# Finer-grained handoffs and a reordered tail: split FFN product signals, final projection and output store in halves, last FFN block moved ahead of the linear-attention work

A Trainium2 kernel in raw Bass, reviewed for correctness before it was run.

## The reference

~~~python
import numpy as np
import jax
import jax.numpy as jnp
def _softmax(x, axis=-1):
    return jax.nn.softmax(x, axis=axis)
def _gelu(x):
    return jax.nn.gelu(x, approximate=True)
def _silu(x):
    return jax.nn.silu(x)
def _sigmoid(x):
    return jax.nn.sigmoid(x)
def _layernorm(x, axis=-1, eps=1e-05):
    m = jnp.mean(x, axis=axis, keepdims=True)
    v = jnp.var(x, axis=axis, keepdims=True)
    return (x - m) / jnp.sqrt(v + eps)
def _scatter_add(tgt, idx, src, axis=0):
    return tgt.at[idx].add(src)
def _segment_sum(src, seg, n):
    return jax.ops.segment_sum(src, seg, n)
kernel_name = 'mk_cond_seq_d2_seqx_r8_58cd03'
def setup_inputs(seed: int=0):
    np.random.seed(seed)
    _w = jnp.asarray
    def _rec_inputs():
        import jax
        import jax.numpy as jnp
        _rk = jax.random.key(seed)
        x = -0.0002928 + 1 * jax.random.normal(jax.random.fold_in(_rk, 1), (2, 512, 128), jnp.float32)
        _lenS = 512 - jax.random.randint(jax.random.fold_in(_rk, 7), (2,), 0, max(1, 512 // 4) + 1, jnp.int32)
        _lenS2 = 512 - jax.random.randint(jax.random.fold_in(_rk, 8), (2,), 0, max(1, 512 // 4) + 1, jnp.int32)
        cond_1024 = 0.0061147 + 1.02565 * jax.random.normal(jax.random.fold_in(_rk, 11), (2, 128), jnp.float32)
        return (x, cond_1024)
    x, cond_1024 = _rec_inputs()
    def _L0_cond_setup():
        import jax, jax.numpy as jnp
        import numpy as np
        B, S, D, H, F = (4, 128, 128, 16, 512)
        EPS = 1e-06
        NEG = -1000000000.0
        def _mat(k, m, n):
            return jax.random.normal(k, (m, n), dtype=jnp.float32) / np.sqrt(m)
        def _ln(x, g, b):
            mu = jnp.mean(x, -1, keepdims=True)
            var = jnp.var(x, -1, keepdims=True)
            return (x - mu) * jax.lax.rsqrt(var + EPS) * g + b
        def _mha(x, wq, wk, wv, wo, bias):
            b, s, dm = x.shape
            dh = dm // H
            q = (x @ wq).reshape(b, s, H, dh)
            k = (x @ wk).reshape(b, s, H, dh)
            v = (x @ wv).reshape(b, s, H, dh)
            scores = jnp.einsum('bqhd,bkhd->bhqk', q, k) / np.sqrt(dh) + bias
            a = jax.nn.softmax(scores, axis=-1)
            o = jnp.einsum('bhqk,bkhd->bqhd', a, v).reshape(b, s, dm)
            return o @ wo
        def _biases(s):
            idx = jnp.arange(s)
            dist = jnp.abs(idx[:, None] - idx[None, :]).astype(jnp.float32)
            grid_bias = -dist
            reg_bias = jnp.where(dist <= 1, 0.0, NEG)
            ent_bias = jnp.where(idx[:, None] // 2 == idx[None, :] // 2, 0.0, NEG)
            sem_bias = jnp.zeros((s, s), jnp.float32)
            return (grid_bias, reg_bias, ent_bias, sem_bias)
        key = jax.random.key(seed)
        ks = jax.random.split(key, 32)
        d = {'x': jax.random.normal(ks[0], (B, S, D), dtype=jnp.float32), 't_emb': jax.random.normal(ks[1], (B, D), dtype=jnp.float32), 'ln1_g': jnp.ones((D,), jnp.float32), 'ln1_b': jnp.zeros((D,), jnp.float32), 'ln2_g': jnp.ones((D,), jnp.float32), 'ln2_b': jnp.zeros((D,), jnp.float32), 'ada_w': _mat(ks[2], D, 6 * D), 'ada_b': jnp.zeros((6 * D,), jnp.float32), 'fus_wg': _mat(ks[3], 4 * D, 4), 'fus_bg': jnp.zeros((4,), jnp.float32), 'fus_wo': _mat(ks[4], D, D), 'ffn_w1': _mat(ks[5], D, F), 'ffn_w2': _mat(ks[6], F, D), 'ffn_w3': _mat(ks[7], D, F)}
        i = 8
        for p in ('grid', 'reg', 'ent', 'sem'):
            for w in ('wq', 'wk', 'wv', 'wo'):
                d[f'{p}_{w}'] = _mat(ks[i], D, D)
                i += 1
        return d
    _L0_cond_all = _L0_cond_setup()
    _L0_cond_in = {k: v for k, v in _L0_cond_all.items() if k in ('ln1_g', 'ln1_b', 'ln2_g', 'ln2_b', 'ada_w', 'ada_b', 'grid_wq', 'grid_wk', 'grid_wv', 'grid_wo', 'reg_wq', 'reg_wk', 'reg_wv', 'reg_wo', 'ent_wq', 'ent_wk', 'ent_wv', 'ent_wo', 'sem_wq', 'sem_wk', 'sem_wv', 'sem_wo', 'fus_wg', 'fus_bg', 'fus_wo', 'ffn_w1', 'ffn_w2', 'ffn_w3')}
    del _L0_cond_all
    def _L1_cond_setup():
        import jax, jax.numpy as jnp
        import numpy as np
        H = 16
        EPS = 1e-05
        def layer_norm(x, g, b):
            mu = jnp.mean(x, axis=-1, keepdims=True)
            var = jnp.var(x, axis=-1, keepdims=True)
            return (x - mu) * jax.lax.rsqrt(var + EPS) * g + b
        key = jax.random.key(seed)
        ks = jax.random.split(key, 8)
        B, T, D, TE = (4, 512, 128, 128)
        s = 0.02
        return {'x': jax.random.normal(ks[0], (B, T, D), jnp.float32), 'emb': jax.random.normal(ks[1], (B, 1, TE), jnp.float32), 'gate_msa': jax.random.normal(ks[2], (B, 1, D), jnp.float32), 'norm_g': jnp.ones((D,), jnp.float32), 'norm_b': jnp.zeros((D,), jnp.float32), 'Wq': jax.random.normal(ks[3], (D, D), jnp.float32) * s, 'bq': jnp.zeros((D,), jnp.float32), 'Wk': jax.random.normal(ks[4], (D, D), jnp.float32) * s, 'bk': jnp.zeros((D,), jnp.float32), 'Wv': jax.random.normal(ks[5], (D, D), jnp.float32) * s, 'bv': jnp.zeros((D,), jnp.float32), 'emb_W': jax.random.normal(ks[6], (TE, 2 * D), jnp.float32) * s, 'emb_b': jnp.zeros((2 * D,), jnp.float32), 'sn_g': jnp.ones((D,), jnp.float32), 'sn_b': jnp.zeros((D,), jnp.float32), 'out_W': jax.random.normal(ks[7], (D, D), jnp.float32) * s, 'out_b': jnp.zeros((D,), jnp.float32)}
    _L1_cond_all = _L1_cond_setup()
    _L1_cond_in = {k: v for k, v in _L1_cond_all.items() if k in ('norm_g', 'norm_b', 'Wq', 'bq', 'Wk', 'bk', 'Wv', 'bv', 'emb_W', 'emb_b', 'sn_g', 'sn_b', 'out_W', 'out_b')}
    del _L1_cond_all
    return {'x': x, 'cond_1024': cond_1024, 'L0_cond_ln1_g': _L0_cond_in['ln1_g'], 'L0_cond_ln1_b': _L0_cond_in['ln1_b'], 'L0_cond_ln2_g': _L0_cond_in['ln2_g'], 'L0_cond_ln2_b': _L0_cond_in['ln2_b'], 'L0_cond_ada_w': _L0_cond_in['ada_w'], 'L0_cond_ada_b': _L0_cond_in['ada_b'], 'L0_cond_grid_wq': _L0_cond_in['grid_wq'], 'L0_cond_grid_wk': _L0_cond_in['grid_wk'], 'L0_cond_grid_wv': _L0_cond_in['grid_wv'], 'L0_cond_grid_wo': _L0_cond_in['grid_wo'], 'L0_cond_reg_wq': _L0_cond_in['reg_wq'], 'L0_cond_reg_wk': _L0_cond_in['reg_wk'], 'L0_cond_reg_wv': _L0_cond_in['reg_wv'], 'L0_cond_reg_wo': _L0_cond_in['reg_wo'], 'L0_cond_ent_wq': _L0_cond_in['ent_wq'], 'L0_cond_ent_wk': _L0_cond_in['ent_wk'], 'L0_cond_ent_wv': _L0_cond_in['ent_wv'], 'L0_cond_ent_wo': _L0_cond_in['ent_wo'], 'L0_cond_sem_wq': _L0_cond_in['sem_wq'], 'L0_cond_sem_wk': _L0_cond_in['sem_wk'], 'L0_cond_sem_wv': _L0_cond_in['sem_wv'], 'L0_cond_sem_wo': _L0_cond_in['sem_wo'], 'L0_cond_fus_wg': _L0_cond_in['fus_wg'], 'L0_cond_fus_bg': _L0_cond_in['fus_bg'], 'L0_cond_fus_wo': _L0_cond_in['fus_wo'], 'L0_cond_ffn_w1': _L0_cond_in['ffn_w1'], 'L0_cond_ffn_w2': _L0_cond_in['ffn_w2'], 'L0_cond_ffn_w3': _L0_cond_in['ffn_w3'], 'L1_cond_norm_g': _L1_cond_in['norm_g'], 'L1_cond_norm_b': _L1_cond_in['norm_b'], 'L1_cond_Wq': _L1_cond_in['Wq'], 'L1_cond_bq': _L1_cond_in['bq'], 'L1_cond_Wk': _L1_cond_in['Wk'], 'L1_cond_bk': _L1_cond_in['bk'], 'L1_cond_Wv': _L1_cond_in['Wv'], 'L1_cond_bv': _L1_cond_in['bv'], 'L1_cond_emb_W': _L1_cond_in['emb_W'], 'L1_cond_emb_b': _L1_cond_in['emb_b'], 'L1_cond_sn_g': _L1_cond_in['sn_g'], 'L1_cond_sn_b': _L1_cond_in['sn_b'], 'L1_cond_out_W': _L1_cond_in['out_W'], 'L1_cond_out_b': _L1_cond_in['out_b']}
def reference(x, cond_1024, L0_cond_ln1_g, L0_cond_ln1_b, L0_cond_ln2_g, L0_cond_ln2_b, L0_cond_ada_w, L0_cond_ada_b, L0_cond_grid_wq, L0_cond_grid_wk, L0_cond_grid_wv, L0_cond_grid_wo, L0_cond_reg_wq, L0_cond_reg_wk, L0_cond_reg_wv, L0_cond_reg_wo, L0_cond_ent_wq, L0_cond_ent_wk, L0_cond_ent_wv, L0_cond_ent_wo, L0_cond_sem_wq, L0_cond_sem_wk, L0_cond_sem_wv, L0_cond_sem_wo, L0_cond_fus_wg, L0_cond_fus_bg, L0_cond_fus_wo, L0_cond_ffn_w1, L0_cond_ffn_w2, L0_cond_ffn_w3, L1_cond_norm_g, L1_cond_norm_b, L1_cond_Wq, L1_cond_bq, L1_cond_Wk, L1_cond_bk, L1_cond_Wv, L1_cond_bv, L1_cond_emb_W, L1_cond_emb_b, L1_cond_sn_g, L1_cond_sn_b, L1_cond_out_W, L1_cond_out_b):
    import jax
    import jax.numpy as jnp
    def _L0_cond_ref(x, t_emb, ln1_g, ln1_b, ln2_g, ln2_b, ada_w, ada_b, grid_wq, grid_wk, grid_wv, grid_wo, reg_wq, reg_wk, reg_wv, reg_wo, ent_wq, ent_wk, ent_wv, ent_wo, sem_wq, sem_wk, sem_wv, sem_wo, fus_wg, fus_bg, fus_wo, ffn_w1, ffn_w2, ffn_w3):
        import jax, jax.numpy as jnp
        import numpy as np
        B, S, D, H, F = (4, 128, 128, 16, 512)
        EPS = 1e-06
        NEG = -1000000000.0
        def _mat(k, m, n):
            return jax.random.normal(k, (m, n), dtype=jnp.float32) / np.sqrt(m)
        def _ln(x, g, b):
            mu = jnp.mean(x, -1, keepdims=True)
            var = jnp.var(x, -1, keepdims=True)
            return (x - mu) * jax.lax.rsqrt(var + EPS) * g + b
        def _mha(x, wq, wk, wv, wo, bias):
            b, s, dm = x.shape
            dh = dm // H
            q = (x @ wq).reshape(b, s, H, dh)
            k = (x @ wk).reshape(b, s, H, dh)
            v = (x @ wv).reshape(b, s, H, dh)
            scores = jnp.einsum('bqhd,bkhd->bhqk', q, k) / np.sqrt(dh) + bias
            a = jax.nn.softmax(scores, axis=-1)
            o = jnp.einsum('bhqk,bkhd->bqhd', a, v).reshape(b, s, dm)
            return o @ wo
        def _biases(s):
            idx = jnp.arange(s)
            dist = jnp.abs(idx[:, None] - idx[None, :]).astype(jnp.float32)
            grid_bias = -dist
            reg_bias = jnp.where(dist <= 1, 0.0, NEG)
            ent_bias = jnp.where(idx[:, None] // 2 == idx[None, :] // 2, 0.0, NEG)
            sem_bias = jnp.zeros((s, s), jnp.float32)
            return (grid_bias, reg_bias, ent_bias, sem_bias)
        s = x.shape[1]
        gb, rb, eb, sb = _biases(s)
        ada = jax.nn.silu(t_emb) @ ada_w + ada_b
        sh_m, sc_m, g_m, sh_f, sc_f, g_f = jnp.split(ada, 6, axis=1)
        nx = _ln(x, ln1_g, ln1_b) * (1 + sc_m[:, None, :]) + sh_m[:, None, :]
        o1 = _mha(nx, grid_wq, grid_wk, grid_wv, grid_wo, gb)
        o2 = _mha(nx, reg_wq, reg_wk, reg_wv, reg_wo, rb)
        o3 = _mha(nx, ent_wq, ent_wk, ent_wv, ent_wo, eb)
        o4 = _mha(nx, sem_wq, sem_wk, sem_wv, sem_wo, sb)
        gate = jax.nn.softmax(jnp.concatenate([o1, o2, o3, o4], axis=-1) @ fus_wg + fus_bg, axis=-1)
        fused = (gate[..., 0:1] * o1 + gate[..., 1:2] * o2 + gate[..., 2:3] * o3 + gate[..., 3:4] * o4) @ fus_wo
        x = x + g_m[:, None, :] * fused
        nx2 = _ln(x, ln2_g, ln2_b) * (1 + sc_f[:, None, :]) + sh_f[:, None, :]
        ffn = jax.nn.silu(nx2 @ ffn_w1) * (nx2 @ ffn_w3) @ ffn_w2
        return x + g_f[:, None, :] * ffn
    def _L1_cond_ref(x, emb, gate_msa, norm_g, norm_b, Wq, bq, Wk, bk, Wv, bv, emb_W, emb_b, sn_g, sn_b, out_W, out_b):
        import jax, jax.numpy as jnp
        import numpy as np
        H = 16
        EPS = 1e-05
        def layer_norm(x, g, b):
            mu = jnp.mean(x, axis=-1, keepdims=True)
            var = jnp.var(x, axis=-1, keepdims=True)
            return (x - mu) * jax.lax.rsqrt(var + EPS) * g + b
        B, T, D = x.shape
        dh = D // H
        xn = layer_norm(x, norm_g, norm_b)
        q = (xn @ Wq + bq).reshape(B, T, H, dh)
        k = (xn @ Wk + bk).reshape(B, T, H, dh)
        v = (xn @ Wv + bv).reshape(B, T, H, dh)
        q = jax.nn.softmax(q, axis=-1)
        k = jax.nn.softmax(k, axis=1)
        ctx = jnp.einsum('bnhd,bnhl->bhdl', k, v)
        y = jnp.einsum('bnhd,bhdl->bnhl', q, ctx).reshape(B, T, D)
        emb_out = jax.nn.silu(emb) @ emb_W + emb_b
        scale, shift = jnp.split(emb_out, 2, axis=-1)
        h = layer_norm(y, sn_g, sn_b) * (1.0 + scale) + shift
        h = jax.nn.silu(h) @ out_W + out_b
        return x + gate_msa * h
    x = _L0_cond_ref(x, cond_1024, L0_cond_ln1_g, L0_cond_ln1_b, L0_cond_ln2_g, L0_cond_ln2_b, L0_cond_ada_w, L0_cond_ada_b, L0_cond_grid_wq, L0_cond_grid_wk, L0_cond_grid_wv, L0_cond_grid_wo, L0_cond_reg_wq, L0_cond_reg_wk, L0_cond_reg_wv, L0_cond_reg_wo, L0_cond_ent_wq, L0_cond_ent_wk, L0_cond_ent_wv, L0_cond_ent_wo, L0_cond_sem_wq, L0_cond_sem_wk, L0_cond_sem_wv, L0_cond_sem_wo, L0_cond_fus_wg, L0_cond_fus_bg, L0_cond_fus_wo, L0_cond_ffn_w1, L0_cond_ffn_w2, L0_cond_ffn_w3)
    x = _L1_cond_ref(x, cond_1024[:, None, :], cond_1024[:, None, :], L1_cond_norm_g, L1_cond_norm_b, L1_cond_Wq, L1_cond_bq, L1_cond_Wk, L1_cond_bk, L1_cond_Wv, L1_cond_bv, L1_cond_emb_W, L1_cond_emb_b, L1_cond_sn_g, L1_cond_sn_b, L1_cond_out_W, L1_cond_out_b)
    return x
_drawn_inputs = setup_inputs
def setup_inputs(seed=0):
    import zlib
    import numpy as np
    out = dict(_drawn_inputs(seed))
    spreads = {'L0_cond_ln1_g': (1.0, 0.2),
     'L0_cond_ln1_b': (0.0, 0.1),
     'L0_cond_ln2_g': (1.0, 0.2),
     'L0_cond_ln2_b': (0.0, 0.1),
     'L0_cond_ada_b': (0.0, 0.1),
     'L0_cond_fus_bg': (0.0, 0.272),
     'L1_cond_norm_g': (1.0, 0.6),
     'L1_cond_norm_b': (0.0, 0.275),
     'L1_cond_bq': (0.0, 0.8),
     'L1_cond_bk': (0.0, 0.8),
     'L1_cond_bv': (0.0, 0.1),
     'L1_cond_emb_b': (0.0, 0.424),
     'L1_cond_sn_g': (1.0, 0.6),
     'L1_cond_sn_b': (0.0, 0.783),
     'L1_cond_out_b': (0.0, 0.1)}
    factors = {'L1_cond_Wq': 8.0, 'L1_cond_Wk': 8.0, 'L1_cond_emb_W': 2.728}
    for name, (base, spread) in spreads.items():
        noise = np.random.default_rng([zlib.crc32(name.encode()), seed]).standard_normal(out[name].shape)
        drawn = base * np.exp(spread * noise) if base else spread * noise
        out[name] = jnp.asarray(drawn.astype(out[name].dtype))
    for name, factor in factors.items():
        out[name] = (out[name] * factor).astype(out[name].dtype)
    return out
~~~

## The kernel before

This version passed the check below.

Parts that the change does not touch are left out, as marked.

~~~python
from contextlib import ExitStack
import concourse.bass as bass
from concourse import mybir
F32 = mybir.dt.float32
BF16 = mybir.dt.bfloat16
ALU = mybir.AluOpType
ACT = mybir.ActivationFunctionType
AX = mybir.AxisListType
P = 128
B, S, D = 2, 512, 128
T = B * S
NT = T // P
QT = S // P
H, DH = 16, 8
G = 4
NG = H // G
F = 512
FT = F // P
SCALE = 1.0 / DH ** 0.5
TERMS = 6
DATA = TERMS * DH
MROW = 64
OUTS = 16 * 2 * 3
LOADS = 16 * (2 + 1)
ROWS = MROW + 3 * G
STEPS = 2 * B * NG
VW = 32
WARM = 20
LOOPED = STEPS // 4 - 1
C_GAIN, C_BIAS, C_NG, C_NB, C_BK, C_COND, C_ADA, C_END = 0, 3, 6, 7, 8, 9, 11, 17
A_W, A_GW, A_ID, A_HM, A_LM, A_END = 17, 17 + 768, 17 + 1024, 17 + 1152, 17 + 1280, 17 + 1304
R_G, R_BQ, R_BV, R_OB, R_COND, R_FB, R_END = 0, 256, 384, 512, 640, 896, 900
W_WO, W_FWO, W_FWG, W_W1, W_W3, W_W2, W_QV, W_K, W_OUT, W_END = (
    0, 512, 640, 656, 1168, 1680, 2192, 2448, 2576, 2704)
T_AT = (8, 11, 18, 22)
def program(nc, x, pk_a, pk_b, pk_c, rows, cst_bf, stk_c, stk_o, out):
    ctx = ExitStack()
    with ctx:
        def sb(name, shape, dt=F32):
            return ctx.enter_context(nc.sbuf_tensor(name, shape, dt))
        def sem(name):
            return ctx.enter_context(nc.semaphore(name))
        qk_dram = [[nc.dram_tensor(f"qk_{t}{s}", [B * NG, G, DH, TERMS, S], BF16).ap() for s in "kq"] for t in "gs"]
# ... lines 44 to 114 left out
        OUT_BANKS = ((0, 1, 4), (2, 3, 6), (0, 1, 4), (0, 1, 7))
        OW = D + 4
        LAST = ((0, 1, 7), (2, 3, 4))
        ps = ctx.enter_context(nc.psum_tensor("ps", [P, 8, 512], F32))
# ... lines 119 to 143 left out
        def _(sp):
            xs = x.rearrange("b (t p) d -> b p t d", p=P)
            sp.dma_start(x_sb[:, 0:QT, :], xs[0]).then_inc(sm["x0_in"], 16)
            sp.dma_start(pa[:, :], pk_a).then_inc(sm["pa_in"], 16)
            sp.dma_start(x_sb[:, QT:NT, :], xs[1]).then_inc(sm["x1_in"], 16)
            sp.dma_start(wb[:, 0:512], pk_b[:, 0:512]).then_inc(sm["wqk_in"], 16)
            sp.dma_start(rw[:, :], rows).then_inc(sm["rw_in"], 16)
            sp.dma_start(wb[:, 512:1536], pk_b[:, 512:1536]).then_inc(sm["wb_in"], 16)
            stk_r = stk[:, :, :, :, :].rearrange("r a b c d -> r (a b c d)")
            sp.dma_start(stk_r[DATA:MROW, :], stk_c).then_inc(sm["cst_in"], 16)
            sp.dma_start(stk_r[MROW:ROWS, :], stk_o).then_inc(sm["cst_in"], 16)
            sp.dma_start(cb[:, :], cst_bf).then_inc(sm["cst_in"], 16)
            sp.dma_start(wc[:, 0:W_W1], pk_c[:, 0:W_W1]).then_inc(sm["wo_in"], 16)
            sp.dma_start(wc[:, W_W1:W_END], pk_c[:, W_W1:W_END]).then_inc(sm["wc_in"], 16)
            def parts_out(i):
                b, n = i // 4, i % 4
# ... lines 160 to 162 left out
                for k, (j0, c, first) in enumerate(runs):
                    sp.wait_ge(sm[f"part{k + 1}"], i + 1)
                    src = parts_mem[:, n, first:first + (c if side else 1), b, :]
                    sp.dma_start(dst[:, j0:j0 + c, :], src if side else src.broadcast_to([P, c, S])) \
# ... lines 167 to 174 left out
            def max_rows(step, u):
                sp.wait_ge(sm["mt_evac"], step + 1)
                sp.dma_start(stk[MROW:ROWS, u, 1, :, :],
                             mrow[:, u % 2, :].unsqueeze(1).broadcast_to([3 * G, G, S])).then_inc(m_done[u], 16)
            def neighbours():
                sp.wait_ge(sm["tok_act"], 3 * NT)
                for slot, to, at, edge, tile_to, tile_at in ((0, 1, 0, 0, 1, 0), (2, 0, 1, P - 1, 0, 1)):
                    far = P - 1 - edge
                    end = (NT - 1) * (edge > 0)
                    for dst, src in ((kv[to:to + P - 1, slot], kv[at:at + P - 1, 1]),
                                     (kv[edge:edge + 1, slot, :, tile_to:tile_to + NT - 1],
                                      kv[far:far + 1, 1, :, tile_at:tile_at + NT - 1]),
                                     (kv[edge:edge + 1, slot, :, end], kv[edge:edge + 1, 1, :, end])):
                        sp.dma_start(dst, src).then_inc(sm["kv_moved"], 16)
            for i in range(3):
                parts_out(i)
            sp.wait_ge(sm["cst_in"], 48)
            sp.wait_ge(qk_out[0][0], OUTS)
            load(0, 0)
            parts_out(3)
            sp.wait_ge(qk_out[1][0], OUTS)
            load(1, 0)
            for i in range(4, 8):
                parts_out(i)
            for u in range(2, 4):
                load(u, 1)
            max_rows(0, 0)
            neighbours()
            for ty in range(2):
                sp.wait_ge(qk_out[ty][1], OUTS)
            def steps(it, last):
                for u in range(4):
                    n = 4 * it + u
                    if not (last and u == 3):
                        max_rows(n + 1, (u + 1) % 4)
                    if not last:
                        sp.wait_ge(sm["a_free"], 2 + 4 * (n + 1))
                        load(u, 2 * (it + 1) + u // 2)
            with sp.Fori(0, LOOPED) as it:
                steps(it, False)
            steps(LOOPED, True)
            for b in range(B):
                sp.wait_ge(sm["o_ready"], b + 1)
                sp.dma_start(out[b].rearrange("(t p) d -> p t d", p=P), x_sb[:, QT * b:QT * (b + 1), :]) \
                    .then_inc(sm["out_done"], 16)
            sp.wait_ge(sm["out_done"], 32)
        @block.gpsimd
        def _(gp):
            link = chainer(gp, sm["gp_chain"])
            link(gp.memset(mhalf[:, :], -0.5))
            def inv_std(k, eps, t0, t1, var, ready):
                gp.wait_ge(*var)
                link(gp.tensor_scalar(rstd[:, k, t0:t1], mv[:, k, t0:t1, 1], eps, None, ALU.add))
                gp.tensor_tensor(rstd[:, k, t0:t1], rstd[:, k, t0:t1], mhalf[:, t0:t1], ALU.pow).then_inc(ready, 1)
            for b in range(B):
                inv_std(0, 1e-6, QT * b, QT * (b + 1), (sm["var1"], b + 1), sm["rstd1"])
            gp.memset(vb[:, :, :, :, :], 1.0).then_inc(sm["ones_set"], 1)
            gp.wait_ge(sm["nx_ready"], 2)
            for par in range(2):
                gp.tensor_copy(nxs[:, :, par::2], nxb[:, :, 1 - par::2]).then_inc(sm["nxs_ready"], 1)
            l5 = ls[:, :].rearrange("p (n c) -> p n c", n=5)
            def spread_v(u, bg):
                gp.tensor_copy(vb[:, u, :, :, 0:DH].rearrange("p k h (o c) -> p o k h c", o=1),
                               vc[:, u % 2, bass.ds(bg, 1)].rearrange("p o k (h c) -> p o k h c", h=G)).then_inc(v_done[u], 1)
# ... lines 239 to 244 left out
            for n in range(5):
                ins = gp.tensor_tensor(pv[:, n], kv[:, n, 0], ql[:, 0 if n < 3 else 1], ALU.mult)
            link(ins)
            pg = prod[:, :].rearrange("p (g d) -> p g d", d=DH)
            link(gp.tensor_tensor(pg[:, :, 0:4], pg[:, :, 0:4], pg[:, :, 4:8], ALU.add))
            link(gp.tensor_tensor(pg[:, :, 0:2], pg[:, :, 0:2], pg[:, :, 2:4], ALU.add))
            link(gp.tensor_tensor(ls[:, :].unsqueeze(2), pg[:, :, 0:1], pg[:, :, 1:2], ALU.add))
            lr = ls[:, 0:3 * NT * H].rearrange("p (n h) -> p n h", h=H)
            gp.tensor_tensor(lr, lr, lmask.unsqueeze(2).broadcast_to([P, 3 * NT, H]), ALU.add).then_inc(sm["loc_scores"], 1)
            with gp.Fori(0, LOOPED) as it:
                for u in range(4):
                    gp.wait_ge(sm["a_free"], 2 + 4 * (4 * it + u + 1))
                    spread_v(u, 2 * (it + 1) + u // 2)
            gp.wait_ge(sm["loc_max"], 1)
            gp.tensor_tensor(l5[:, 0:3, :], l5[:, 0:3, :], lsm[:, 0:1, :].broadcast_to([P, 3, NT * H]), ALU.subtract)
            gp.tensor_tensor(l5[:, 3:5, :], l5[:, 3:5, :], lsm[:, 1:2, :].broadcast_to([P, 2, NT * H]), ALU.subtract) \
                .then_inc(sm["loc_soft"], 1)
            gp.wait_ge(sm["loc_exp"], 1)
            link(gp.tensor_tensor(lsm[:, :, :], l5[:, 0:4:3, :], l5[:, 1:5:3, :], ALU.add))
            gp.tensor_tensor(lsm[:, 0, :], lsm[:, 0, :], l5[:, 2, :], ALU.add).then_inc(sm["loc_sum"], 1)
            for n in range(5):
                w = ls[:, n * NT * H:(n + 1) * NT * H].unsqueeze(2).broadcast_to([P, NT * H, DH])
# ... lines 267 to 295 left out
        def _(act):
# ... lines 297 to 328 left out
            for j in range(NT, 3 * NT):
                act.wait_ge(sm["tok_mm"], j + 1)
                src = bank(2 + j % 4)
                if j < 2 * NT:
                    dst = kv[:, 1:4:2, :, j - NT, :]
                    act.activation(dst, src.rearrange("p (n a d) -> p n a d", n=2, a=2), ACT.Copy).then_inc(sm["tok_act"], 1)
                else:
                    act.activation(kv[:, 4, :, j - 2 * NT, :], src[:, 0:256].rearrange("p (a d) -> p a d", a=2), ACT.Copy) \
# ... lines 337 to 357 left out
                            act.wait_ge(sm["loc_soft"], 1)
                            act.activation(ls[:, :], ls[:, :], ACT.Exp).then_inc(sm["loc_exp"], 1)
            def gate_exp(k):
                act.wait_ge(sm["logits"], k + 1)
                act.activation(gate[:, k], gate[:, k], ACT.Exp).then_inc(sm["gate_exp"], 1)
            act.wait_ge(sm["grid1_out"], OUTS)
            act.wait_ge(sm["sem1_out"], OUTS)
            act.wait_ge(sm["primed"], 1)
            with act.Fori(0, LOOPED) as it:
                steps(it, False)
            steps(LOOPED, True)
            o_evac(STEPS)
            def nx2(b):
                act.wait_ge(sm["xT2"], b + 1)
                act.activation(nT[:, b, :], bank((5, 0)[b]), ACT.Identity, scale=ga[:, 1, b:b + 1],
                               bias=ba[:, 1, b:b + 1]).then_inc(sm["nx2"], 1)
            def h_tanh(b, f):
                n = FT * b + f
                act.wait_ge(sm["h_mm"], n + 1)
                if n >= 2:
                    act.wait_ge(sm["h_v"], n - 1)
                act.activation(th[:, n % 2], bank(2 + 2 * (n % 2)), ACT.Tanh, scale=0.5).then_inc(sm["h_tanh"], 1)
            def nx3(b):
                act.wait_ge(sm["xT3"], b + 1)
                act.activation(nT[:, b, :], bank(LAST[b][0]), ACT.Identity, scale=pa[:, C_NG:C_NG + 1],
                               bias=pa[:, C_NB:C_NB + 1]).then_inc(sm["nx3"], 1)
            def k_exp(b):
                act.wait_ge(sm["k_max"], b + 1)
                act.activation(kx[:, b, :], bank(LAST[b][2]), ACT.Exp, bias=ksm[:, b, 2:3],
                               accum_out=ksm[:, b, 3:4]).then_inc(sm["k_exp"], 1)
            def q_exp(b):
                act.wait_ge(sm["q_max"], b + 1)
                qb = q_sb[:, QT * b:QT * (b + 1), :]
                act.activation(qb, qb, ACT.Exp).then_inc(sm["q_exp"], 1)
            def k_copy(b):
                act.wait_ge(sm["kt_mm"], b + 1)
                act.activation(kt_sb[:, QT * b:QT * (b + 1), :], bank(LAST[b][2]).rearrange("p (t d) -> p t d", t=QT),
                               ACT.Copy).then_inc(sm["kt_sb"], 1)
            def q_copy(b):
                act.wait_ge(sm["qT"], b + 1)
                act.activation(qT_sb[:, b, :], bank(LAST[b][0]), ACT.Copy).then_inc(sm["qT_sb"], 1)
            def h4(b):
                act.wait_ge(sm["xT4"], b + 1)
                act.activation(hT[:, b, :], bank(LAST[b][0]), ACT.Identity, scale=ga[:, 2, b:b + 1],
                               bias=ba[:, 2, b:b + 1]).then_inc(sm["h4"], 1)
                act.wait_ge(sm["h4"], b + 1)
                act.activation(t4[:, b, :], hT[:, b, :], ACT.Tanh, scale=0.5).then_inc(sm["h4_tanh"], 1)
            def o_copy(t):
                act.wait_ge(sm["oT"], t + 1)
                act.activation(oT_sb[:, t % QT], bank(5 + t % 2 * 2).rearrange("p (i c) -> p i c", i=4), ACT.Copy) \
                    .then_inc(sm["oT_sb"], 1)
            gate_exp(0)
            o_copy(4)
            o_copy(5)
            o_copy(6)
            gate_exp(1)
            o_copy(7)
            gate_exp(2)
            nx2(0)
            h_tanh(0, 0)
            gate_exp(3)
            h_tanh(0, 1)
            h_tanh(0, 2)
            h_tanh(0, 3)
            nx2(1)
            h_tanh(1, 0)
            h_tanh(1, 1)
            nx3(0)
            h_tanh(1, 2)
            k_exp(0)
            q_exp(0)
            h_tanh(1, 3)
            k_copy(0)
            q_copy(0)
            nx3(1)
            k_exp(1)
            q_exp(1)
            h4(0)
            k_copy(1)
            q_copy(1)
            h4(1)
        @block.vector
        def _(dve):
            link = chainer(dve, sm["dve_chain"])
            def stats(k, t, src):
                link(dve.bn_stats(bst[:, t, :], src))
                return dve.bn_aggr(mv[:, k, t, :], bst[:, t, :])
            def normalise(k, t, dst, src):
                return dve.tensor_scalar(dst, src, mv[:, k, t, 0:1], rstd[:, k, t:t + 1], ALU.subtract, ALU.mult)
            dve.memset(parts_mem[:, 0, 0, 0, :], 0.0).then_inc(sm["warm_in"], 1)
            for b in range(B):
                dve.wait_ge(sm[f"x{b}_in"], 16)
                for t in range(QT * b, QT * (b + 1)):
                    ins = dve.bn_stats(bst[:, t, :], x_sb[:, t, :])
                link(ins)
                for t in range(QT * b, QT * (b + 1)):
                    ins = dve.bn_aggr(mv[:, 0, t, :], bst[:, t, :])
                ins.then_inc(sm["var1"], 1)
            dve.wait_ge(sm["tanh_c"], 1)
            link(dve.scalar_tensor_tensor(sil[:, 1, :], sil[:, 0, :], 1.0, pa[:, C_COND:C_COND + B], ALU.add, ALU.mult))
            dve.tensor_scalar(sil[:, 2, :], sil[:, 1, :], 0.5, None, ALU.mult).then_inc(sm["siluT"], 1)
            dve.wait_ge(sm["siluT"], 1)
            dve.tensor_copy(silb[:, :, :], sil[:, 2, :].unsqueeze(2).broadcast_to([P, B, P])).then_inc(sm["silb_ready"], 1)
            for b in range(B):
                dve.wait_ge(sm["var1"], b + 1)
                dve.wait_ge(sm["rstd1"], b + 1)
                for t in range(QT * b, QT * (b + 1)):
                    normalise(0, t, xh1[:, t, :], x_sb[:, t, :]).then_inc(sm["xh1_ready"], 1)
            dve.wait_ge(sm["ada_mm"], 1)
            link(dve.tensor_tensor(ada[:, :, :], bank(2)[:, 0:12].rearrange("p (j b) -> p j b", b=B),
# ... lines 468 to 471 left out
            link(dve.scalar_tensor_tensor(ba[:, :, :], sc, 1.0,
                                          pa[:, C_BIAS:C_BIAS + 3].unsqueeze(2).broadcast_to([P, 3, B]), ALU.add, ALU.mult))
            dve.tensor_tensor(ba[:, :, :], ba[:, :, :], ada[:, 3:6, :], ALU.add).then_inc(sm["ga_ready"], 1)
            dve.wait_ge(sm["gr_mm"], 1)
            dve.wait_ge(sm["rw_in"], 16)
            link(dve.tensor_tensor(gr[:, :, :], bank(3).rearrange("p (b c) -> p b c", b=B),
                                   rw[:, R_G:R_G + 256].unsqueeze(1).broadcast_to([P, B, 256]), ALU.add))
            dve.tensor_scalar(gr[:, :, D:2 * D], gr[:, :, D:2 * D], 0.5, None, ALU.mult).then_inc(sm["gr_ready"], 1)
            for i in range(9):
                if i < 8:
# ... lines 482 to 485 left out
                    dve.scalar_tensor_tensor(resid[i % 3], bank(4 + n), SCALE if n % 2 else 1.0, parts_mem[:, n, 0, b, :],
                                             ALU.mult, ALU.subtract).then_inc(sm["resid1"], 1)
                if i >= 1:
                    b, n = (i - 1) // 4, (i - 1) % 4
# ... lines 490 to 518 left out
            def o_norm(n, ty, slot):
# ... lines 520 to 522 left out
                inv = orec[:, :].rearrange("p (q h) -> p q h", q=QT).unsqueeze(3).broadcast_to([P, QT, G, DH])
                dve.tensor_tensor(dst, t4d[:, :, :, 0:DH], inv, ALU.mult).then_inc(sm["o_norm"], 1)
            def fold():
                dve.wait_ge(sm["fold_mm"], 1)
# ... lines 527 to 580 left out
            def x1_pair(k):
# ... lines 582 to 586 left out
                for m in range(8):
# ... lines 588 to 591 left out
                    src = bank(OUT_BANKS[k][j])[:, OW * i:OW * i + D] if i < 3 else \
                        bank(OUT_BANKS[k][2])[:, OW * j:OW * j + D]
                    dve.scalar_tensor_tensor(x_sb[:, t, :], src, g[:, j, i:i + 1], x_sb[:, t, :], ALU.mult, ALU.add) \
                        .then_inc(sm["x1_step"], 1)
            def norm_stats(k, b, src, ready, done=0):
# ... lines 597 to 602 left out
            def xhat(k, b, src, var, inv, ready):
                dve.wait_ge(inv, b + 1)
                dve.wait_ge(var, b + 1)
                for t in range(QT):
                    normalise(k, QT * b + t, xh[:, QT * b + t, :], src[:, t, :]).then_inc(ready, 1)
            def tiles(b):
                return x_sb[:, QT * b:QT * (b + 1), :]
            def early_stats2(b):
                dve.wait_ge(sm["x1_step"], 16 * b + 8)
                for t in range(2):
                    dve.bn_stats(bst[:, QT * b + t, :], tiles(b)[:, t, :])
            def stats2(b):
                dve.wait_ge(sm["x1_step"], 16 * (b + 1))
                norm_stats(1, b, tiles(b), sm["var2"], done=2)
            def xh2(b):
                xhat(1, b, tiles(b), sm["var2"], sm["rstd2"], sm["xh2_ready"])
            with dve.Fori(0, LOOPED) as it:
                steps(it, False)
            l5 = ls[:, :].rearrange("p (n c) -> p n c", n=5)
            dve.wait_ge(sm["loc_scores"], 1)
            link(dve.tensor_tensor(lsm[:, :, :], l5[:, 0:4:3, :], l5[:, 1:5:3, :], ALU.max))
            dve.tensor_tensor(lsm[:, 0, :], lsm[:, 0, :], l5[:, 2, :], ALU.max).then_inc(sm["loc_max"], 1)
            steps(LOOPED, True)
            def ffn(b, f):
                n = FT * b + f
                dve.wait_ge(sm["h_tanh"], n + 1)
                dve.scalar_tensor_tensor(hv[:, n % 2], th[:, n % 2], 1.0, bank(2 + 2 * (n % 2)), ALU.add, ALU.mult) \
                    .then_inc(sm["h_v"], 1)
                dve.wait_ge(sm["h_v"], n + 1)
                dve.tensor_tensor(u_sb[:, f, b, :], hv[:, n % 2], bank(3 + 2 * (n % 2)), ALU.mult).then_inc(sm["u_ready"], 1)
            def x2(b):
                dve.wait_ge(sm["y_mm"], b + 1)
                hb = xh[:, QT * b:QT * (b + 1), :]
                link(dve.tensor_tensor(hb, bank(6).rearrange("p (t d) -> p t d", t=QT),
                                       gr[:, b:b + 1, D:2 * D].broadcast_to([P, QT, D]), ALU.mult))
                dve.tensor_tensor(tiles(b), tiles(b), hb, ALU.add).then_inc(sm["x2_done"], 1)
                dve.wait_ge(sm["x2_done"], b + 1)
                norm_stats(2, b, tiles(b), sm["var3"])
            def xh3(b):
                xhat(2, b, tiles(b), sm["var3"], sm["rstd3"], sm["xh3_ready"])
            def k_max(b):
                k = ksm[:, b, :]
                dve.wait_ge(sm["k_mm"], b + 1)
                link(dve.tensor_reduce(k[:, 0:1], bank(LAST[b][2]), AX.X, ALU.max))
                link(dve.tensor_tensor(k[:, 1:2], k[:, 0:1], pa[:, C_BK:C_BK + 1], ALU.add))
                dve.tensor_tensor(k[:, 2:3], pa[:, C_BK:C_BK + 1], k[:, 1:2], ALU.subtract).then_inc(sm["k_max"], 1)
            def heads(b):
                return q_sb[:, QT * b:QT * (b + 1), :].rearrange("p t (h d) -> p (t h) d", d=DH)
            def q_max(b):
                dve.wait_ge(sm["qv_mm"], b + 1)
                x0 = LAST[b][0]
                qv = ps[:, x0:x0 + 2, :].rearrange("p n (t c) -> p (n t) c", t=2)
                link(dve.tensor_tensor(q_sb[:, QT * b:QT * (b + 1), :], qv[:, :, 0:D],
                                       rw[:, R_BQ:R_BQ + P].unsqueeze(1).broadcast_to([P, QT, D]), ALU.add))
                link(dve.tensor_reduce(qmx[:, b, :], heads(b), AX.X, ALU.max))
                dve.tensor_tensor(heads(b), heads(b), qmx[:, b, :].unsqueeze(2).broadcast_to([P, QT * H, DH]), ALU.subtract) \
                    .then_inc(sm["q_max"], 1)
                dve.tensor_tensor(v_sb[:, QT * b:QT * (b + 1), :], qv[:, :, D:2 * D],
                                  rw[:, R_BV:R_BV + P].unsqueeze(1).broadcast_to([P, QT, D]), ALU.add) \
                    .then_inc(sm["qv_ready"], 1)
            def q_sums(b):
                dve.wait_ge(sm["q_exp"], b + 1)
                link(dve.tensor_reduce(qsm[:, b, :], heads(b), AX.X, ALU.add))
                link(dve.reciprocal(qsm[:, b, :], qsm[:, b, :]))
            def context(b):
                dve.wait_ge(sm["k_exp"], b + 1)
                link(dve.reciprocal(ksm[:, b, 4:5], ksm[:, b, 3:4]))
                dve.wait_ge(sm["ctx_mm"], b + 1)
                dve.scalar_tensor_tensor(ctx_sb[:, b, :], bank(LAST[b][1])[:, 0:D], ksm[:, b, 4:5], hmask, ALU.mult, ALU.mult) \
                    .then_inc(sm["ctx_sb"], 1)
            def stats4(b):
                dve.wait_ge(sm["yl_mm"], b + 1)
                yb = xh[:, QT * b:QT * (b + 1), :]
                link(dve.tensor_tensor(yb.rearrange("p t (h d) -> p (t h) d", d=DH),
                                       bank(LAST[b][2]).rearrange("p (g d) -> p g d", d=DH),
                                       qsm[:, b, :].unsqueeze(2).broadcast_to([P, QT * H, DH]), ALU.mult))
                norm_stats(3, b, yb, sm["var4"])
            def xh4(b):
                xhat(3, b, xh[:, QT * b:QT * (b + 1), :], sm["var4"], sm["rstd4"], sm["xh4_ready"])
            def silu4(b):
                dve.wait_ge(sm["h4_tanh"], b + 1)
                dve.scalar_tensor_tensor(t4[:, b, :], t4[:, b, :], 1.0, hT[:, b, :], ALU.add, ALU.mult) \
                    .then_inc(sm["u4"], 1)
            def result(b):
                dve.wait_ge(sm["z_mm"], b + 1)
                dve.wait_ge(sm["gb_ready"], b + 1)
                hb = xh[:, QT * b:QT * (b + 1), :]
                link(dve.tensor_tensor(hb, bank(LAST[b][1]).rearrange("p (t d) -> p t d", t=QT),
                                       cgh[:, b:b + 1, :].broadcast_to([P, QT, D]), ALU.mult))
                dve.tensor_tensor(tiles(b), hb, xgb[:, QT * b:QT * (b + 1), :], ALU.add).then_inc(sm["o_ready"], 1)
            gate_logits(0)
            o_inv(STEPS)
            o_norm(STEPS, 1, B * NG)
            x1_pair(0)
            gate_logits(1)
            early_stats2(0)
            x1_pair(1)
            stats2(0)
            gate_logits(2)
            xh2(0)
            x1_pair(2)
            early_stats2(1)
            ffn(0, 0)
            gate_logits(3)
            x1_pair(3)
            ffn(0, 1)
            ffn(0, 2)
            stats2(1)
            ffn(0, 3)
            xh2(1)
            x2(0)
            ffn(1, 0)
            ffn(1, 1)
            xh3(0)
            ffn(1, 2)
            k_max(0)
            q_max(0)
            ffn(1, 3)
            q_sums(0)
            x2(1)
            context(0)
            xh3(1)
            stats4(0)
            k_max(1)
            xh4(0)
            q_max(1)
            silu4(0)
            q_sums(1)
            result(0)
            context(1)
            stats4(1)
            xh4(1)
            silu4(1)
            result(1)
        @block.tensor
        def _(pe):
            pe.sem_inc(sm["ot_ready"], 1)
            pe.sem_inc(sm["a_free"], 2)
            pe.wait_ge(sm["warm_in"], 1)
            for _ in range(WARM):
                ins = pe.matmul(bank(0), parts_mem[:, 0, 0, 0, 0:P], parts_mem[:, 0, 0, 0, :], start=True, stop=True)
            ins.then_inc(sm["warmed"], 1)
            pe.wait_ge(sm["pa_in"], 16)
            pe.wait_ge(sm["silb_ready"], 1)
            for j in range(6):
                ins = pe.matmul(bank(2)[:, 2 * j:2 * j + 2], pa[:, A_W + P * j:A_W + P * (j + 1)], sil[:, 2, :],
                                start=True, stop=True)
            ins.then_inc(sm["ada_mm"], 1)
            def transposes(bk, src, dst, ready, base):
                for t in range(QT):
                    pe.wait_ge(ready, base + t + 1)
                    ins = pe.transpose(bank(bk)[:, P * t:P * (t + 1)], src[:, base + t, :], ident)
                ins.then_inc(dst, 1)
            for b in range(B):
                transposes(b, xh1, sm["xT1"], sm["xh1_ready"], QT * b)
            for b in range(B):
                ins = pe.matmul(bank(3)[:, 256 * b:256 * (b + 1)], silb[:, b, :], pa[:, A_GW:A_GW + 256],
                                start=True, stop=True)
            ins.then_inc(sm["gr_mm"], 1)
            def qk_product(i):
                b, n = i // 4, i % 4
                pe.wait_ge(sm["nx_ready"], b + 1)
                if i >= 4:
                    pe.wait_ge(sm["resid1"], i - 3)
                pe.matmul(bank(4 + n), wb[:, P * n:P * (n + 1)], nxb[:, b, :], start=True, stop=True).then_inc(sm["qk_mm"], 1)
            def token_product(j, halves=(0, 1)):
                dst = bank(2 + j % 4)
# ... lines 770 to 822 left out
            def score_t(u, kt, h, step):
# ... lines 824 to 829 left out
                if h % 2 == 1:
                    ins.then_inc(sm["st_ready"], 1)
            def weighted(u, kt, step, half):
                if half == 0:
                    pe.wait_ge(sm["st_free"], 2 + 8 * step + 2 * kt + 2)
# ... lines 835 to 928 left out
            with pe.Fori(0, LOOPED) as it:
                steps(it, False)
            steps(LOOPED, True)
            def out_product(t):
                k, j = t // 2, t % 2
                pe.wait_ge(sm["oT_sb"], (QT, QT, NT, NT)[k])
                if k == 1:
                    pe.wait_ge(sm["o_evac"], STEPS + 1)
                elif k >= 2:
                    pe.wait_ge(sm["x1_step"], 8 if k == 2 else 24)
                for i in range(4):
                    bk, c = (OUT_BANKS[k][j], OW * i) if i < 3 else (OUT_BANKS[k][2], OW * j)
                    ins = pe.matmul(bank(bk)[:, c:c + OW], oT_sb[:, t % QT, i, :], wop[:, t // QT, i, :],
                                    start=True, stop=True)
                ins.then_inc(sm["p_mm"], 1)
            def h_products(b, f):
                n = FT * b + f
                pe.wait_ge(sm["nx2"], b + 1)
                if n >= 2:
                    pe.wait_ge(sm["u_ready"], n - 1)
                for k, w in enumerate((W_W1, W_W3)):
                    ins = pe.matmul(bank(2 + 2 * (n % 2) + k), wc[:, w + P * f:w + P * (f + 1)], nT[:, b, :],
                                    start=True, stop=True)
                ins.then_inc(sm["h_mm"], 1)
            def ffn_out(b, f):
                pe.wait_ge(sm["u_ready"], FT * b + f + 1)
                if b > 0 and f == 0:
                    pe.wait_ge(sm["x2_done"], b)
                for t in range(QT):
                    ins = pe.matmul(bank(6)[:, P * t:P * (t + 1)], u_sb[:, f, b, P * t:P * (t + 1)],
                                    wc[:, W_W2 + P * f:W_W2 + P * (f + 1)], start=f == 0 and t == 0,
                                    stop=f == FT - 1 and t == QT - 1)
                if f == FT - 1:
                    ins.then_inc(sm["y_mm"], 1)
            def kqv(b):
                x0, x1, x2 = LAST[b]
                pe.wait_ge(sm["nx3"], b + 1)
                pe.wait_ge(sm["nx2"], B)
                pe.matmul(bank(x2), wc[:, W_K:W_K + D], nT[:, b, :], start=True, stop=True).then_inc(sm["k_mm"], 1)
                for t in range(QT):
                    ins = pe.matmul(ps[:, x0 + t // 2, 256 * (t % 2):256 * (t % 2 + 1)], nT[:, b, P * t:P * (t + 1)],
                                    wc[:, W_QV:W_QV + 256], start=True, stop=True)
                ins.then_inc(sm["qv_mm"], 1)
            def k_back(b):
                pe.wait_ge(sm["k_exp"], b + 1)
                for t in range(QT):
                    ins = pe.transpose(bank(LAST[b][2])[:, P * t:P * (t + 1)], kx[:, b, P * t:P * (t + 1)], ident)
                ins.then_inc(sm["kt_mm"], 1)
            def q_back(b):
                pe.wait_ge(sm["q_exp"], b + 1)
                pe.wait_ge(sm["qv_ready"], b + 1)
                for t in range(QT):
                    ins = pe.transpose(bank(LAST[b][0])[:, P * t:P * (t + 1)], q_sb[:, QT * b + t, :], ident)
                ins.then_inc(sm["qT"], 1)
            def context(b):
                pe.wait_ge(sm["kt_sb"], b + 1)
                pe.wait_ge(sm["qv_ready"], b + 1)
                for t in range(QT):
                    ins = pe.matmul(bank(LAST[b][1])[:, 0:D], kt_sb[:, QT * b + t, :], v_sb[:, QT * b + t, :],
                                    start=t == 0, stop=t == QT - 1)
                ins.then_inc(sm["ctx_mm"], 1)
            def linear_out(b):
                pe.wait_ge(sm["ctx_sb"], b + 1)
                pe.wait_ge(sm["qT_sb"], b + 1)
                for t in range(QT):
                    ins = pe.matmul(bank(LAST[b][2])[:, P * t:P * (t + 1)], qT_sb[:, b, P * t:P * (t + 1)], ctx_sb[:, b, :],
                                    start=True, stop=True)
                ins.then_inc(sm["yl_mm"], 1)
            def last_product(b):
                pe.wait_ge(sm["u4"], b + 1)
                for t in range(QT):
                    ins = pe.matmul(bank(LAST[b][1])[:, P * t:P * (t + 1)], t4[:, b, P * t:P * (t + 1)],
                                    wc[:, W_OUT:W_OUT + D], start=True, stop=True)
                ins.then_inc(sm["z_mm"], 1)
            def xT2(b):
                pe.wait_ge(sm["oT_sb"], NT)
                transposes((5, 0)[b], xh, sm["xT2"], sm["xh2_ready"], QT * b)
            def xT3(b):
                transposes(LAST[b][0], xh, sm["xT3"], sm["xh3_ready"], QT * b)
            def xT4(b):
                transposes(LAST[b][0], xh, sm["xT4"], sm["xh4_ready"], QT * b)
            def keep_warm(bk, n):
                for _ in range(n):
                    pe.matmul(bank(bk)[:, 0:2 * P], ident_b, cb[:, :], start=True, stop=True)
            pe.wait_ge(sm["wc_in"], 16)
            for t in range(2):
                out_product(t)
            pe.wait_ge(sm["o_norm"], STEPS)
            pe.wait_ge(sm["o_evac"], STEPS + 1)
            for q in range(QT):
                ins = pe.transpose(bank(7)[:, P * q:P * (q + 1)], oev[:, P * q:P * (q + 1)], ident)
            ins.then_inc(sm["ot_ready"], 1)
# ... lines 1021 to 1030 left out
            keep_warm(7, 10)
            h_products(0, 0)
            out_product(6)
            out_product(7)
            h_products(0, 1)
            h_products(0, 2)
            ffn_out(0, 0)
            h_products(0, 3)
            ffn_out(0, 1)
            ffn_out(0, 2)
            keep_warm(7, 8)
            ffn_out(0, 3)
            xT2(1)
            keep_warm(7, 8)
            h_products(1, 0)
            h_products(1, 1)
            keep_warm(7, 4)
            ffn_out(1, 0)
            xT3(0)
            h_products(1, 2)
            ffn_out(1, 1)
            kqv(0)
            h_products(1, 3)
            ffn_out(1, 2)
            k_back(0)
            q_back(0)
            ffn_out(1, 3)
            keep_warm(5, 16)
            context(0)
            linear_out(0)
            keep_warm(5, 8)
            xT3(1)
            keep_warm(5, 8)
            kqv(1)
            xT4(0)
            keep_warm(5, 16)
            k_back(1)
            q_back(1)
            keep_warm(5, 8)
            last_product(0)
            context(1)
            keep_warm(5, 8)
            linear_out(1)
            keep_warm(5, 32)
            xT4(1)
# ... lines 1076 to 1111 left out
def kernel(**inputs):
# ... lines 1113 to 1140 left out
    args = [nc.dram_tensor(k, v.shape, mybir.dt.from_np(v.dtype), kind="ExternalInput").ap() for k, v in arrays.items()]
    args.append(nc.dram_tensor("out", (B, S, D), F32, kind="ExternalOutput").ap())
# ... lines 1143 to 1146 left out
~~~

## The change

The change shortens the kernel's tail by letting consumers start sooner. Each of the two FFN products gets its own `h_mm` increment, so the tanh can begin while the second product still runs. The last projection is split into two halves in two different PSUM banks, and the result is stored in four pairs of token tiles instead of two batches. The last FFN step of batch 1 is also issued before the key/query softmax of batch 0 on the three engines involved, so that `x2(1)` starts earlier.

~~~diff
--- before.py
+++ after.py
@@ -212,13 +212,13 @@
                         load(u, 2 * (it + 1) + u // 2)
             with sp.Fori(0, LOOPED) as it:
                 steps(it, False)
             steps(LOOPED, True)
-            for b in range(B):
-                sp.wait_ge(sm["o_ready"], b + 1)
-                sp.dma_start(out[b].rearrange("(t p) d -> p t d", p=P), x_sb[:, QT * b:QT * (b + 1), :]) \
-                    .then_inc(sm["out_done"], 16)
-            sp.wait_ge(sm["out_done"], 32)
+            for pair in range(NT // 2):
+                sp.wait_ge(sm["o_ready"], pair + 1)
+                dst = out.rearrange("b (n t p) d -> p (b n) t d", n=2, p=P)
+                sp.dma_start(dst[:, pair], x_sb[:, 2 * pair:2 * pair + 2, :]).then_inc(sm["out_done"], 16)
+            sp.wait_ge(sm["out_done"], 16 * (NT // 2))
         @block.gpsimd
         def _(gp):
             link = chainer(gp, sm["gp_chain"])
             link(gp.memset(mhalf[:, :], -0.5))
@@ -372,9 +372,9 @@
                 act.activation(nT[:, b, :], bank((5, 0)[b]), ACT.Identity, scale=ga[:, 1, b:b + 1],
                                bias=ba[:, 1, b:b + 1]).then_inc(sm["nx2"], 1)
             def h_tanh(b, f):
                 n = FT * b + f
-                act.wait_ge(sm["h_mm"], n + 1)
+                act.wait_ge(sm["h_mm"], 2 * n + 1)
                 if n >= 2:
                     act.wait_ge(sm["h_v"], n - 1)
                 act.activation(th[:, n % 2], bank(2 + 2 * (n % 2)), ACT.Tanh, scale=0.5).then_inc(sm["h_tanh"], 1)
             def nx3(b):
@@ -423,11 +423,11 @@
             h_tanh(1, 0)
             h_tanh(1, 1)
             nx3(0)
             h_tanh(1, 2)
+            h_tanh(1, 3)
             k_exp(0)
             q_exp(0)
-            h_tanh(1, 3)
             k_copy(0)
             q_copy(0)
             nx3(1)
             k_exp(1)
@@ -628,8 +628,9 @@
                 dve.wait_ge(sm["h_tanh"], n + 1)
                 dve.scalar_tensor_tensor(hv[:, n % 2], th[:, n % 2], 1.0, bank(2 + 2 * (n % 2)), ALU.add, ALU.mult) \
                     .then_inc(sm["h_v"], 1)
                 dve.wait_ge(sm["h_v"], n + 1)
+                dve.wait_ge(sm["h_mm"], 2 * n + 2)
                 dve.tensor_tensor(u_sb[:, f, b, :], hv[:, n % 2], bank(3 + 2 * (n % 2)), ALU.mult).then_inc(sm["u_ready"], 1)
             def x2(b):
                 dve.wait_ge(sm["y_mm"], b + 1)
                 hb = xh[:, QT * b:QT * (b + 1), :]
@@ -683,14 +684,18 @@
                 dve.wait_ge(sm["h4_tanh"], b + 1)
                 dve.scalar_tensor_tensor(t4[:, b, :], t4[:, b, :], 1.0, hT[:, b, :], ALU.add, ALU.mult) \
                     .then_inc(sm["u4"], 1)
             def result(b):
-                dve.wait_ge(sm["z_mm"], b + 1)
                 dve.wait_ge(sm["gb_ready"], b + 1)
-                hb = xh[:, QT * b:QT * (b + 1), :]
-                link(dve.tensor_tensor(hb, bank(LAST[b][1]).rearrange("p (t d) -> p t d", t=QT),
-                                       cgh[:, b:b + 1, :].broadcast_to([P, QT, D]), ALU.mult))
-                dve.tensor_tensor(tiles(b), hb, xgb[:, QT * b:QT * (b + 1), :], ALU.add).then_inc(sm["o_ready"], 1)
+                for half in range(2):
+                    t = slice(QT * b + 2 * half, QT * b + 2 * half + 2)
+                    dve.wait_ge(sm["z_mm"], 2 * b + half + 1)
+                    ins = dve.tensor_tensor(xh[:, t, :], bank(LAST[b][1 - half])[:, 0:2 * D].rearrange("p (t d) -> p t d", t=2),
+                                            cgh[:, b:b + 1, :].broadcast_to([P, 2, D]), ALU.mult)
+                link(ins)
+                for half in range(2):
+                    t = slice(QT * b + 2 * half, QT * b + 2 * half + 2)
+                    dve.tensor_tensor(x_sb[:, t, :], xh[:, t, :], xgb[:, t, :], ALU.add).then_inc(sm["o_ready"], 1)
             gate_logits(0)
             o_inv(STEPS)
             o_norm(STEPS, 1, B * NG)
             x1_pair(0)
@@ -714,13 +719,13 @@
             ffn(1, 0)
             ffn(1, 1)
             xh3(0)
             ffn(1, 2)
+            ffn(1, 3)
             k_max(0)
             q_max(0)
-            ffn(1, 3)
+            x2(1)
             q_sums(0)
-            x2(1)
             context(0)
             xh3(1)
             stats4(0)
             k_max(1)
@@ -946,11 +951,10 @@
                 pe.wait_ge(sm["nx2"], b + 1)
                 if n >= 2:
                     pe.wait_ge(sm["u_ready"], n - 1)
                 for k, w in enumerate((W_W1, W_W3)):
-                    ins = pe.matmul(bank(2 + 2 * (n % 2) + k), wc[:, w + P * f:w + P * (f + 1)], nT[:, b, :],
-                                    start=True, stop=True)
-                ins.then_inc(sm["h_mm"], 1)
+                    pe.matmul(bank(2 + 2 * (n % 2) + k), wc[:, w + P * f:w + P * (f + 1)], nT[:, b, :],
+                              start=True, stop=True).then_inc(sm["h_mm"], 1)
             def ffn_out(b, f):
                 pe.wait_ge(sm["u_ready"], FT * b + f + 1)
                 if b > 0 and f == 0:
                     pe.wait_ge(sm["x2_done"], b)
@@ -995,12 +999,14 @@
                                     start=True, stop=True)
                 ins.then_inc(sm["yl_mm"], 1)
             def last_product(b):
                 pe.wait_ge(sm["u4"], b + 1)
-                for t in range(QT):
-                    ins = pe.matmul(bank(LAST[b][1])[:, P * t:P * (t + 1)], t4[:, b, P * t:P * (t + 1)],
-                                    wc[:, W_OUT:W_OUT + D], start=True, stop=True)
-                ins.then_inc(sm["z_mm"], 1)
+                for half in range(2):
+                    for j in range(2):
+                        t = 2 * half + j
+                        ins = pe.matmul(bank(LAST[b][1 - half])[:, P * j:P * (j + 1)], t4[:, b, P * t:P * (t + 1)],
+                                        wc[:, W_OUT:W_OUT + D], start=True, stop=True)
+                    ins.then_inc(sm["z_mm"], 1)
             def xT2(b):
                 pe.wait_ge(sm["oT_sb"], NT)
                 transposes((5, 0)[b], xh, sm["xT2"], sm["xh2_ready"], QT * b)
             def xT3(b):
@@ -1047,15 +1053,15 @@
             keep_warm(7, 4)
             ffn_out(1, 0)
             xT3(0)
             h_products(1, 2)
+            h_products(1, 3)
+            kqv(0)
             ffn_out(1, 1)
-            kqv(0)
-            h_products(1, 3)
             ffn_out(1, 2)
+            ffn_out(1, 3)
             k_back(0)
             q_back(0)
-            ffn_out(1, 3)
             keep_warm(5, 16)
             context(0)
             linear_out(0)
             keep_warm(5, 8)
~~~

## The check

The check is the build for the chip, then a run in the instruction-level simulator with its race detector on. The run must end, and the outputs must be finite and agree with the reference within bounds. The ways it can end:

A. it passes
B. a data race: two accesses to the same memory (SBUF, PSUM or DRAM) that nothing orders, a PSUM bank conflict among them
C. a semaphore race: a wait that different increments can meet, or an increment or clear that is not ordered with a wait and can change what the wait sees
D. deadlock or hang: instructions wait on each other for ever, whether the build finds the cycle, the simulator stops, or the run times out
E. NaN or inf turns up in an output or on the way
F. wrong values: finite, but they differ from the reference by more than the check allows
G. a read of memory that was never written or still holds another tile's data, or an access out of bounds
H. the build refuses the kernel: no space, an operand or instruction that the hardware rules do not allow, or a check of the builder such as low-precision accumulation
I. the chip stops the program with an error

## The review, before the run

**`h_mm` counts.** PE now increments twice per `h_products`, so after call n the value is 2n+2 and ends at 16. ACT waits `2 * n + 1`, which covers only the W1 product in bank `2 + 2 * (n % 2)`, and that is the only bank tanh reads. DVE's first op reads that bank after `h_tanh`. Before its second op reads bank `3 + 2 * (n % 2)`, the new `dve.wait_ge(sm["h_mm"], 2 * n + 2)` covers the W3 product. One engine increments, in program order. Bank reuse is still held by `u_ready >= n - 1`, which follows both reads of step n-2. `th` reuse is still held by `h_v`.

**Reordered tail, deadlock.**
- PE: `h_products(1, 2)` needs `u_ready` 5. `h_products(1, 3)` needs 6, given by `ffn(1, 1)`. `kqv(0)` needs `nx3` 1. Then `ffn_out(1, 1..3)` need 6, 7, 8, and then `k_back(0)` needs `k_exp` 1.
- ACT: `nx3(0)` needs `xT3(0)`, which PE issues before `h_products(1, 2)`. Both tanh steps follow, then `k_exp(0)`.
- DVE: `xh3(0)` precedes `ffn(1, 2)` and `ffn(1, 3)`. Then come `k_max(0)`, `q_max(0)`, and `x2(1)` on `y_mm` 2.
- `y_mm` 2 needs only `u_ready` 8, already produced. `k_exp(0)` needs `k_max(0)`, which precedes `x2(1)`. No cycle.

**Banks in the reordered part.**
- `kqv(0)` writes 7, 0 and 1. `nx2 >= 2` and `nx3 >= 1` cover ACT's reads of bank 0. The `x1_pair(3)` reads precede `ffn(0, 1)`, so the `u_ready` waits cover them.
- `keep_warm(5, 16)` overwrites the bank of the n = 7 W3 product. `ffn_out(1, 3)` waits `u_ready` 8 and still stands before it.
- `xT3(1)` and `kqv(1)` write banks 2, 3 and 4, also after that wait.
- Bank 6 accumulation is interleaved only with writes to other banks.
- `nx3` overwrites `nT[:, b]` only after `xT3(b)`, which follows every `h_products(b, *)` on PE.

**Split last product.** Half 0 goes to `LAST[b][1]` (1, then 3) and half 1 to `LAST[b][0]` (0, then 2). The second bank is a new use.
- It last held the `xT4` transpose, read by `h4(b)`. The chain `h4`, `h4_tanh`, `u4` ends at `pe.wait_ge(sm["u4"], b + 1)`.
- DVE's `q_max` reads of it are covered by `qv_ready`, and ACT's `q_copy` read by `qT_sb`.
- While DVE reads half 0, PE writes the other bank, so there is no bank collision. Later visible PE work uses banks 2 to 5, not 0 or 1.
- Each matmul is a single `start=True, stop=True` group on its own columns, so clearing written-bits does no harm.

**`result`.** `z_mm` waits are 1, 2, 3, 4 against two increments per batch. The two multiplies write disjoint `xh` tiles, and one `link` on the last covers both, as in the `bn_stats` loops that already passed. `xT4`'s reads of `xh` finish before `u4`. `gb_ready` is still awaited before `x_sb` is overwritten. Shapes are all `[P, 2, D]`.

**Store.** `o_ready` reaches 4, and pair waits are 1 to 4 in the order of the tile writes. In the rearrange, b has stride 65536 and n has stride 32768 with count 2, so `(b n)` merges to one stride. Pair `2b + n` is rows 256n onward of batch b, matching `x_sb[:, 2 * pair:2 * pair + 2, :]`. The final wait is 64 for four DMAs.

**Numerics.** The same operations run on the same operands, and no buffer is newly read before it is written.

**Least trust.** The place is the borrowed bank `LAST[b][0]` in `last_product`, because the end of the PE program after `xT4(1)` is not shown. A `keep_warm` on bank 2 there would collide, but every visible late one uses bank 5. An unseen waiter on `h_mm`, `z_mm` or `o_ready` with old counts would also matter, though every visible one was updated.

A 90%, B 4%, C 1%, D 2%, E 0.5%, F 1%, G 0.5%, H 1%, I 0%.

Forecast: A

## The result

The version passed the check.

## Which parts matter

Each of these was run through the same check:

- the change without its part at lines 216 to 220 (from `for b in range(B):`) of the kernel before: failed with a data race ("RaceCondition: Single-core race (core 0) / READ(x_sb) without proper synchronization with prior op WRITE(x_sb) which is DVE instruction #607, but this READ is only synchronized with DVE instructions through #606. The current op is SDMA packets on HWDGE queue of SP (qSPDynamicHW) engines 0,1,2,3,4,5,6,7,8,9,10,11,12,13,14,15 (#105 on engine 0). / Prior Instruction I-1921 : DVE TensorTensor out=[dt.float32@x_sb_set+256:[[1024, 128], [1, 256]]] in=[dt.float32@kv_set+2304:[[10240, 128], [1, 256]], dt.float32@prod_set+4352:[[5120, 128], [1, 256]]] op=AluOpTyp")
- the change without its part at lines 950 to 952 (from `ins = pe.matmul(bank(2 + 2 * (n % 2) + k), wc[:, w + P * f:w + P * (f `) of the kernel before: deadlocked ("DeadlockException: Deadlock detected! / simulate(): machine quiescent with 54 timeline(s) still parked — deadlock: /   core 0 I-1772: parked on SemWait { wait: SyncWait { sync_type: semaphore, id: 177, ant_name: Some("h_mm"), wait_mode: sem_ge_imm, wait_value: Some(4), wait_reg: None }, receive_overhead_ns: 7 }")
- the change without its part at lines 999 to 1057 (from `for t in range(QT):`) of the kernel before: deadlocked ("DeadlockException: Deadlock detected! / simulate(): machine quiescent with 13 timeline(s) still parked — deadlock: /   core 0 I-1922: parked on SemWait { wait: SyncWait { sync_type: semaphore, id: 209, ant_name: Some("z_mm"), wait_mode: sem_ge_imm, wait_value: Some(2), wait_reg: None }, receive_overhead_ns: 7 }")

## Why

The version passed. Three runs, each with one part of the change put back, show that its producers and consumers had to change together.

**`h_mm`.** PE now increments after each of the two products. ACT waits `2 * n + 1` and reads only the W1 bank. DVE waits `2 * n + 2` before it reads `bank(3 + 2 * (n % 2))`.

With the old single increment the run deadlocked on `h_mm` with `wait_value: Some(4)`. ACT's values are odd, so the waiter is DVE's second wait at n = 1, in `ffn(0, 1)`.
- On PE the order is `h_products(0, 0)`, `(0, 1)`, `(0, 2)`, `ffn_out(0, 0)`, `h_products(0, 3)`. On DVE it is `ffn(0, 0)`, then `ffn(0, 1)`.
- One increment per call gives 3 after `h_products(0, 2)`. `h_products(0, 3)` would give the fourth, but it first waits for `u_ready` 2.
- `ffn(0, 1)` raises `u_ready` to 2 only after its own wait for 4. Each waits for the other.

Two smaller slips are not run. Leaving ACT at `n + 1` would let tanh at n = 1 start on the increments of n = 0. Without DVE's second wait, nothing would order its read after the W3 product.

**`z_mm`.** `result` waits 1, 2, 3, 4 against two increments in each `last_product`. With the old PE part the run deadlocked on `z_mm` at 2, which is half 1 of `result(0)`.
- On PE, `last_product(0)` precedes `context(1)` and `linear_out(1)`. On DVE, `result(0)` precedes `context(1)`.
- The old `last_product(0)` gives 1. PE's `linear_out(1)` waits for `ctx_sb` 2, which DVE's `context(1)` gives after `result(0)`.
- The call of `last_product(1)` is not in the printed lines. It waits for `u4` 2, and `silu4(1)` also follows `result(0)`.

**The borrowed bank.** Half 1 goes to `LAST[b][0]`. Its last visible reader before that is `h4(b)`, and `pe.wait_ge(sm["u4"], b + 1)` comes after `h4` and `h4_tanh`. Half 0 lies in another bank, so DVE can read it while PE writes half 1. Both halves in one bank would put that read beside PE writes in the same bank and quadrants (not run).

**`o_ready`.** DVE now increments once per pair of tiles, and the four stores wait 1 to 4. The old store for b = 0 waits for 1 and reads tiles 0 to 3. That run raced: the unordered write is at `x_sb_set+256` with 256 elements per partition, which is tiles 2 and 3, the second add of `result(0)`. The message says the read is synchronised only through DVE #606, while that write is #607.

**The reorder.** `h_products(1, 3)` needs `u_ready` 6, given by `ffn(1, 1)`, so moving it ahead of `kqv(0)` closes no cycle. `ffn_out(1, 3)` waits for `u_ready` 8 before `keep_warm(5, 16)` overwrites the bank of the last W3 product.

**Not settled.** The third run put back the last product and the PE order together, and its report names only `z_mm`. Whether the new PE order works only together with the new DVE and ACT orders was not run separately. The runs give no timings, so the gain is not shown.

## On a chip

The pass does not show that the tail is faster on a chip. The four stores share `out_done`, and by the Trainium skill's "DMA: Bandwidth & Descriptors" only the full count shows that all data have landed; the code waits for the total of 64, so completion does not depend on which store ends first.

## The review in hindsight

The forecast was right. What decided it was counting each changed semaphore on both sides: 16 increments of `h_mm` against `2 * n + 1` and `2 * n + 2`, two `z_mm` and two `o_ready` increments per batch against waits 1 to 4. The three runs with parts put back failed on `h_mm`, `z_mm` and the store's wait on `o_ready`.

Tracing the borrowed bank from `xT4` through `h4`, `h4_tanh` and `u4` closed the riskiest new reuse. The review also said openly that the PE program after `xT4(1)` was out of view.

One small gap: for `kqv(0)` it covered ACT's reads of bank 0 but not of bank 7, which `o_copy` reads for odd tiles. The order is there: `out_product(6)` and `out_product(7)` wait for `oT_sb` at `NT`, earlier on PE.

## What to carry to other kernels

When one semaphore increment is split into several, recompute every wait on it. In the runs above, too few increments ended in a deadlock, and a store that kept its low wait value raced with a write it no longer covered. When work is halved so that a reader can start early, put the halves in different PSUM banks, since the Trainium skill's "PSUM — Partial Sum Buffer" calls two engines on one bank and quadrant at once an error. Then trace the last reader of the borrowed bank to a wait on the new writer.
